# A change to a kernel

A Trainium2 kernel in raw Bass. Each change is traced through the code before it is run; then its result is given, and at the end why.

## The kernel

This version passes the check below. Parts that the changes do not touch are left out, as marked.

~~~python
from contextlib import ExitStack
import numpy as np
import concourse.bass as bass
from concourse import mybir
ALU = mybir.AluOpType
ACT = mybir.ActivationFunctionType
F32 = mybir.dt.float32
I32 = mybir.dt.int32
BF16 = mybir.dt.bfloat16
AX_X = mybir.AxisListType.X
P = 128
D = 256
C = 2
# ... lines 14 to 16 left out
RING = 12
LEAD = 8
G = 7
# ... lines 20 to 24 left out
BIG = 1.0e6
LOWEST = -3.0e38
class Link:
    def __init__(self, eng, sem, per, i):
        self.eng, self.sem, self.per, self.n, self.i = eng, sem, per, 0, i
    def __call__(self, ins):
        self.n += 1
        ins.then_inc(self.sem, 1)
        self.eng.wait_ge(self.sem, self.i * self.per + self.n)
    def close(self):
        assert self.n == self.per, (self.n, self.per)
def build(nc, a, out):
    x, src, dst, ew = a["x"], a["src"], a["dst"], a["edge_weight"]
    N, E = x.shape[0], src.shape[0]
    NT = -(-N // P)
    NS = NT // 2
    LAST = N - (NT - 1) * P
    ET = -(-E // P)
    EC = -(-ET // P)
# ... lines 44 to 47 left out
    TW = EC * P + SLOTS + 1
# ... lines 49 to 51 left out
    assert NT % (2 * G) == 0 and STEP_SLOTS % RING == 0 and TAIL
    with ExitStack() as ctx:
# ... lines 54 to 57 left out
        def sem(name):
            return ctx.enter_context(nc.semaphore(name))
        def dram(name, shape, dt=F32):
            return nc.dram_tensor(name, shape, dt, kind="Internal").ap()
        xn_dram = dram("xn_dram", (NT * P, D))
        pair_dram = dram("pair_dram", (NT * P, 2 * D))
        tile_ends_dram = dram("tile_ends_dram", (2, EC, P))
        bounds_dram = dram("bounds_dram", (NT, 2), I32)
        resident = sb("resident", [P, C * NT * P])
        h0T = resident[:, :].rearrange("p (c n) -> p c n", c=C)
        srcT = sb("srcT", [P, TW])
        dstT = sb("dstT", [P, TW])
        ewT = sb("ewT", [P, TW])
        msg = [sb(f"msg{s}", [P, D]) for s in range(RING)]
        sel = [sb(f"sel{s}", [P, P]) for s in range(RING)]
        src_stage = [sb(f"src_stage{h}", [P, SLOTS + 1], I32) for h in range(2)]
        rem_msg = sb("rem_msg", [P, D])
        rem_sel = sb("rem_sel", [P, P])
        rem_src = sb("rem_src", [P, 1], I32)
        bounds = sb("bounds", [1, 2 * NT], I32)
# ... lines 78 to 84 left out
        wqkvT = sb("wqkvT", [P, C, QC * P])
        mixW = sb("mixW", [P, QC, P])
        wresT = sb("wresT", [P, 4, D])
        w1T = sb("w1T", [P, C, D])
        w2T = sb("w2T", [P, C, D])
# ... lines 90 to 97 left out
        h0_sums = sb("h0_sums", [P, C, NT])
        route_w = sb("route_w", [P, NT])
        work = sb("work", [P, 11072])
        def view(base, at, *shape):
            n = 1
            for s in shape:
                n *= s
            v = base[:, at:at + n]
            if len(shape) == 2:
                v = v.rearrange("p (a b) -> p a b", b=shape[1])
            if len(shape) == 3:
                v = v.rearrange("p (a b c) -> p a b c", b=shape[1], c=shape[2])
            return v
        banks = [psum(f"bank{b}", [P, 512]) for b in range(5)]
        qkv = psum("qkv", [P, 3, 2, 2, P])
        agg = banks[3:5]
# ... lines 114 to 136 stand in the diff
                for c in range(EC):
                    n = min(P, FULL - c * P)
                    sp.dma_start(t[:n, c, :], arr[c * P * P:(c * P + n) * P].rearrange("(p j) -> p j", j=P)
                                 ).then_inc(rows_landed, 16)
                    if n < P:
                        sp.dma_start(t[n:n + 1, c, :TAIL], arr[FULL * P:E].rearrange("(p j) -> p j", p=1)
                                     ).then_inc(rows_landed, 16)
            sp.wait_ge(ends_out, 2)
            for k in range(2):
                sp.dma_start(tile_ends_dram[k], endsT[:EC, k, :]).then_inc(ends_stored, 16)
            sp.wait_ge(ends_stored, 32)
            sp.dma_start(ends_bc[:NT], tile_ends_dram.rearrange("k c j -> k (c j)").partition_broadcast(NT)
                         ).then_inc(ends_landed, 16)
            sp.wait_ge(bounds_ready, 1)
            sp.dma_start(bounds_dram, lohi_i[:NT]).then_inc(bounds_stored, 16)
            sp.wait_ge(bounds_stored, 16)
            sp.dma_start(bounds[:, :], bounds_dram.rearrange("t k -> (t k)").rearrange("(a n) -> a n", a=1)
                         ).then_inc(bounds_landed, 16)
        def params_act(act):
            def load(dst_ap, src_ap):
                act.dma_start(dst_ap, src_ap).then_inc(params_landed, 16)
            load(wqkvT[:, :, :], a["wqkvT"][2].rearrange("(c p) o -> p c o", p=P))
            act.wait_ge(consts_ready, 9)
            for g in range(4):
                load(mixW[32 * g:32 * g + 32, :, 32 * g:32 * g + 32], a["w_pw"][g])
            load(wresT[:, :, :], a["wresT"].rearrange("(c p) o -> p c o", p=P))
            load(w1T[:, :, :], a["W1T"].rearrange("(c p) o -> p c o", p=P))
            load(w2T[:, :, :], a["W2T"].rearrange("(c p) o -> p c o", p=P))
            load(b2_row[:, :], a["b2"].partition_broadcast(P))
            load(bres_row[:, :], a["b_res"].partition_broadcast(P))
            load(wr_row[:, :], a["wr"].partition_broadcast(P))
            load(b1_col, a["b1"])
            load(br_col, a["br"].partition_broadcast(P))
            load(eps_col, a["eps"].partition_broadcast(P))
            load(gam, a["gamma"])
            load(bet, a["beta"])
            load(wdw, a["w_dw"][2])
        n_params = 1 + 4 + 3 + 3 + 3 + 3
        def tables_pool(pool):
            g = nc.gpsimd
            g.iota(iota[:, :], [[1, P]], base=0, channel_multiplier=0,
                   allow_small_or_imprecise_dtypes=True).then_inc(consts_ready, 1)
            g.iota(tile_col[:, :], [[P, NT]], base=0, channel_multiplier=0,
                   allow_small_or_imprecise_dtypes=True).then_inc(consts_ready, 1)
            g.iota(iota_m, [[1, EC * P]], base=0, channel_multiplier=0,
                   allow_small_or_imprecise_dtypes=True).then_inc(consts_ready, 1)
            g.iota(thr, [[0, 1]], base=0, channel_multiplier=P,
                   allow_small_or_imprecise_dtypes=True).then_inc(consts_ready, 1)
            g.memset(zeros[:, :], 0.0).then_inc(consts_ready, 1)
            g.memset(ones[:, :], 1.0).then_inc(consts_ready, 1)
            pool.wait_ge(consts_ready, 6)
            g.affine_select(out=ident[:, :], in_=zeros[:, :], compare_op=ALU.not_equal, fill=1.0, base=0,
                            pattern=[[-1, P]], channel_multiplier=1).then_inc(consts_ready, 1)
            g.affine_select(out=below[:, :], in_=ones[:, :], compare_op=ALU.is_gt, fill=0.0, base=0,
                            pattern=[[1, P]], channel_multiplier=-1).then_inc(consts_ready, 1)
            g.memset(mixW[:, :, :], 0.0).then_inc(consts_ready, 1)
        N_CONST = 9
        def counted(eng, s, reg, by=1):
            eng.wait_ge(s, eng.snap(reg, min_val=1, max_val=1 << 20))
# ... lines 196 to 210 stand in the diff
            v.tensor_reduce(ends[:, 0, :], rows[:, 1], AX_X, ALU.max)
            v.tensor_reduce(ends[:, 1, :], rows[:, 1], AX_X, ALU.min).then_inc(ends_ready, 1)
            for k in range(2):
                dve.wait_ge(ends_turned, k + 1)
                v.tensor_copy(endsT[:EC, k, :], banks[k][0:EC, 0:P]).then_inc(ends_out, 1)
            for k in range(3 * EC):
# ... lines 217 to 222 stand in the diff
            link(v.tensor_tensor(tmp_m[:NT], tmp_m[:NT], iota_m[:NT], ALU.add))
            v.tensor_reduce(lohi[:NT, 0:1], tmp_m[:NT], AX_X, ALU.min)
            link(v.tensor_scalar(lohi[:NT, 3:4], thr[:NT], float(P - 1), None, ALU.add))
            link(v.tensor_scalar(tmp_m[:NT], ends_bc[:NT, 1, :], lohi[:NT, 3:4], None, ALU.is_le))
            link(v.scalar_tensor_tensor(tmp_m[:NT], iota_m[:NT], 1.0, tmp_m[:NT], ALU.add, ALU.mult))
            v.tensor_scalar(lohi_i[:NT, 0:1], lohi[:NT, 0:1], float(ET), None, ALU.min)
            link(v.tensor_reduce(lohi[:NT, 2:3], tmp_m[:NT], AX_X, ALU.max))
# ... lines 230 to 236 stand in the diff
            for k in range(3 * EC):
                if k < 2:
                    pe.wait_ge(ends_out, k + 1)
                if k >= 3:
                    pe.wait_ge(table_col, k - 2)
                nc.tensor.transpose(banks[k % 3][:, 0:P], rows[:, k // EC, k % EC, :], ident[:, :]
                                    ).then_inc(row_turned, 1)
        def load_ln_exp(act):
# ... lines 245 to 252 stand in the diff
        ln_in, ln_out, h0_ready = sem("ln_in"), sem("ln_out"), sem("h0_ready")
        h0_turned, h0T_ready, gram_used = sem("h0_turned"), sem("h0T_ready"), sem("gram_used")
        gram_done = sem("gram_done")
        norm_link = sem("norm_link")
        NG = NT // G
        qkv_flat = qkv[:, :, :, :, :].rearrange("p a b c d -> p a (b c d)")
        turn_bank = [banks[0][:, 0:D], banks[1][:, 0:D], banks[2][:, 0:D], banks[3][:, 0:D],
# ... lines 260 to 264 left out
        def norm_cols(h):
            pair = [view(st[h], 56 + 16 * q, 2, 8)[:, :, 0:G] for q in range(3)]
            return pair + [st[h][:, 104 + 8 * q:104 + 8 * q + G] for q in range(4)]
# ... lines 268 to 271 left out
        def node_rows(t, first, n):
            if isinstance(first, int):
                r = t[first * P:(first + n) * P, :]
            else:
                r = t[bass.ds(first * P, n * P), :]
            return r.rearrange("(t p) d -> p t d", p=P)
        def norm_sync(sp):
# ... lines 279 to 311 stand in the diff
                var, y, t, num, den, ln, s0 = norm_cols(h)
                dve.wait_ge(x_landed[h], landed)
                for k in range(G - 1):
                    v.bn_stats(stats[:, k], xb[h][:, k])
                v.bn_stats(stats[:, G - 1], xb[h][:, G - 1]).then_inc(stats_ready, 1)
                if isinstance(g, int):
                    dve.wait_ge(stats_ready, g + 1)
                else:
                    counted(dve, stats_ready, stats_turn)
                for k in range(G - 1):
                    v.bn_aggr(mv[:, k], stats[:, k])
                link(v.bn_aggr(mv[:, G - 1], stats[:, G - 1]))
                v.tensor_scalar(var[:, 0], mv[:, :, 1], LN_EPS, None, ALU.add)
# ... lines 325 to 332 stand in the diff
                link(v.tensor_tensor(t[:, 1], var[:, 0], y[:, 0], ALU.mult))
                v.scalar_tensor_tensor(num, t[:, 0], float(D) ** 0.5, y[:, 0], ALU.mult, ALU.mult)
                link(v.scalar_tensor_tensor(s0, t[:, 1], float(D) ** -0.5, y[:, 1], ALU.mult, ALU.mult))
                link(v.tensor_scalar(num, num, 1e-15, BALL, ALU.max, ALU.min))
                link(v.tensor_scalar(den, num, -1.0, 1.0, ALU.mult, ALU.add))
                link(v.reciprocal(den, den))
                v.scalar_tensor_tensor(num, num, 1.0, den, ALU.add, ALU.mult).then_inc(ln_in, 1)
# ... lines 340 to 385 stand in the diff
            def step(g, h, first):
                for k in range(G):
                    pe.wait_ge(h0_ready, g * G + (k + 1))
                    if not first:
                        pe.wait_ge(h0T_ready, g * G + (k + 1 - G))
                    for c in range(C):
                        ins = nc.tensor.transpose(turn_bank[k][:, c * P:(c + 1) * P], hb[h][:, k, c * P:(c + 1) * P],
                                                  ident[:, :])
                    ins.then_inc(h0_turned, 1)
                    for c in range(C):
                        ins = nc.tensor.matmul(gram[:, c * D:(c + 1) * D], hb[h][:, k, c * P:(c + 1) * P], hb[h][:, k],
# ... lines 397 to 404 stand in the diff
                             skip_group_check=True).then_inc(gram_done, 1)
        gsb = view(work, 0, C, D)
        gw = view(work, 512, C, QC * P)
        bn_t = view(work, 2048 + 64, 64)
        gram_read, gw_done, gw_read, stat_done, bn_ready = (
            sem("gram_read"), sem("gw_done"), sem("gw_read"), sem("stat_done"), sem("bn_ready"))
        bn_link, bn_var_ready, bn_seed = sem("bn_link"), sem("bn_var_ready"), sem("bn_seed")
        bn_y = bn_t[:, 32:38]
        def bn_scalar(act):
            link = Link(act, act_bn_link, 1, 0)
            act.wait_ge(bn_var_ready, 1)
            link(nc.scalar.activation(bn_t[:, 40:46], bn_t[:, 16:22], ACT.Ln))
            nc.scalar.activation(bn_y, bn_t[:, 40:46], ACT.Exp, scale=-0.5).then_inc(bn_seed, 1)
        act_bn_link = sem("act_bn_link")
        gw_banks = [[banks[0][:, :], banks[1][:, 0:D]], [banks[2][:, :], banks[3][:, 0:D]]]
        def bn_vector(dve):
            v = nc.vector
            link = Link(dve, bn_link, 10, 0)
            mean, hm, t1, t2 = bn_t[:, 0:2], bn_t[:, 8:14], bn_t[:, 16:22], bn_t[:, 24:30]
            for h in range(2):
                dve.wait_ge(xn_stored[h], 16 * (NG // 2))
            dve.wait_ge(h0T_ready, NT)
            dve.wait_ge(gram_used, NT)
            link(v.tensor_reduce(mean, h0_sums[:, :, :], AX_X, ALU.add))
            v.tensor_scalar(mean, mean, 1.0 / N, None, ALU.mult)
            dve.wait_ge(gram_done, 1)
            v.tensor_scalar(gsb[:, :, :], gram.rearrange("p (c d) -> p c d", c=C), 1.0 / N, None, ALU.mult
# ... lines 432 to 437 left out
            for c in range(C):
# ... lines 439 to 452 left out
            link.close()
        def bn_tensor(pe):
            pe.wait_ge(gram_read, 1)
            pe.wait_ge(params_landed, 16 * n_params)
            pe.wait_ge(h0T_ready, NT)
            for c in range(C):
                for part, (o, n) in enumerate(((0, 512), (512, 256))):
                    for b in range(C):
                        ins = nc.tensor.matmul(gw_banks[c][part], gsb[:, b, c * P:(c + 1) * P], wqkvT[:, b, o:o + n],
                                               start=(b == 0), stop=(b == C - 1))
            ins.then_inc(gw_done, 1)
            pe.wait_ge(gw_read, 1)
            for q in range(QC):
                for c in range(C):
                    nc.tensor.matmul(banks[4][:, q:q + 1], gw[:, c, q * P:(q + 1) * P], ones[:, 0:1],
                                     start=(c == 0), stop=(c == C - 1))
                for c in range(C):
                    ins = nc.tensor.matmul(banks[4][:, 8 + q:9 + q], wqkvT[:, c, q * P:(q + 1) * P],
                                           bn_t[:, c:c + 1], start=(c == 0), stop=(c == C - 1))
            ins.then_inc(stat_done, 1)
        xin = [view(work, D * h, D) for h in range(2)]
        xnin = [view(work, 512 + D * h, D) for h in range(2)]
        h2T = view(work, 1024, QC, 2 * P)
        rk = view(work, 2560, 512)
        vs = view(work, 3072, 512)
        v_raw = view(work, 3584, 512)
        rq = view(work, 9408, 512)
        om = view(work, 4096, 512)
        outT = view(work, 4608, 4, P)
        ft = [view(work, 5120 + D * h, D) for h in range(2)]
        sup = [view(work, 5632 + D * h, D) for h in range(2)]
        supT = view(work, 6144, C, 2 * P)
        gT = view(work, 6656, C, 2 * P)
        u_row = view(work, 7168, D)
        x2b = [view(work, 7424 + D * h, D) for h in range(2)]
        pair = [view(work, 7936, 2, D), view(work, 10176, 2, D)]
        sq_ts = view(work, 8448, QC * P).bitcast(BF16)
        sq_t = view(work, 10688, QC * P // 2).bitcast(BF16).rearrange("p (k c) -> p k c", c=P)
        sq_om = view(work, 8448, D).bitcast(BF16)
        sq_ft = [view(work, 8832 + P * h, P).bitcast(BF16) for h in range(2)]
        mix_s = [view(work, 9216 + 64 * h, 64) for h in range(2)]
# ... lines 494 to 501 left out
        pair_s = view(work, 9344, 64)
# ... lines 503 to 547 left out
        def main_sync(sp):
            def load_xn(i, h):
                after(sp, sup_ready, i * 2 + (h - 1))
                sp.dma_start(xnin[h], row_range(xn_dram, i * (2 * P) + h * P, P)).then_inc(xnin_landed[h], 16)
            def load_x(j, h, n=P):
                after(sp, out_ready, j * 2)
                sp.dma_start(xin[h][:n], row_range(x, j * (2 * P) + h * P, n)).then_inc(xin_landed[h], 16)
            def store(j, h, n=P):
                sp.wait_ge(out_ready, j * 2 + (h + 1))
                sp.dma_start(row_range(pair_dram, j * (2 * P) + h * P, P), pair[h].rearrange("p a d -> p (a d)")
                             ).then_inc(pair_stored[h], 16)
                sp.dma_start(row_range(out, j * (2 * P) + h * P, n), pair[h][:n, 0]).then_inc(base_stored[h], 16)
            sp.wait_ge(bn_ready, 1)
            load_xn(0, 0)
            load_xn(0, 1)
            def step(i):
                load_xn(i, 0)
                load_x(i - 1, 0)
                load_xn(i, 1)
                load_x(i - 1, 1)
                store(i - 1, 0)
                store(i - 1, 1)
# ... lines 570 to 576 left out
        def main_pool(pool):
            pool.wait_ge(table_col, 3 * EC)
            pool.wait_ge(bounds_landed, 16)
            for h in range(2):
                pool.wait_ge(xn_stored[h], 16 * (NG // 2))
# ... lines 582 to 610 left out
        def main_scalar(act):
            s = nc.scalar
            def mix_norms(i, h):
# ... lines 614 to 616 left out
                s.activation(sq_ts, qkv.rearrange("p r i s c -> p (r i s c)"),
                             ACT.Square, accum_out=nsq[h][:, 1:2]).then_inc(nsq_ready, 1)
            def mix_s_seed(i, h, link):
                act.wait_ge(nsq_ready, i * 2 + (h + 1))
                link(s.activation(s_t[h], nsq[h], ACT.Ln, bias=tiny_col))
                s.activation(s_y[h], s_t[h], ACT.Exp, scale=-0.5).then_inc(s_seed, 1)
            def mix_v(i, h):
# ... lines 624 to 626 left out
                s.activation(vs, v_in, ACT.Identity, scale=s_col[h], bias=att_eps_col).then_inc(vs_ready, 1)
# ... lines 628 to 630 left out
            def mix_n3(i, h, link):
# ... lines 632 to 634 left out
                s.activation(n3_y[h], n3_t[h], ACT.Exp, scale=-0.5).then_inc(n3_ready, 1)
# ... lines 636 to 643 left out
            def mix_n4_seed(i, link):
                link(mix_n4(i, 1))
                link(s.activation(n4_t, n4sq, ACT.Ln, bias=tiny_col))
                s.activation(n4_y, n4_t, ACT.Exp, scale=-0.5).then_inc(n4_ready, 1)
            def mix_exp(i):
                act.wait_ge(n4c_ready, i + 1)
                s.activation(e4, n4, ACT.Exp, scale=-2.0).then_inc(th_ready, 1)
            def tail_var_seed(j, link):
                act.wait_ge(var2_ready, j + 1)
                link(s.activation(tail_t, tail_var, ACT.Ln))
                s.activation(tail_y, tail_t, ACT.Exp, scale=-0.5).then_inc(var2_seed, 1)
            def tail_supT(j, h):
                act.wait_ge(sup_turned, j * 2 + (h + 1))
                after(act, w1_done, j)
                s.activation(supT[:, :, h * P:(h + 1) * P], banks[SUP_BANK[h]][:, 0:D].rearrange("p (c n) -> p c n", c=C),
                             ACT.Copy).then_inc(supT_ready, 1)
# ... lines 660 to 665 left out
            def mix_h2(i, q):
                after(act, s2_done, i * 2)
                act.wait_ge(h1_done, i * 3 + (q + 1))
                for e in range(2):
                    k = 2 * q + e
                    ins = s.activation(h2T[:, k], banks[H1_BANK[q]][:, e * D:(e + 1) * D], ACT.Relu,
                                       scale=bn_a[:, k:k + 1], bias=bn_b[:, k:k + 1])
                ins.then_inc(h2_ready, 1)
            def step(i, j):
                mix = Link(act, act_mix_link, 6, i)
                tail = Link(act, act_tail_link, 3, j)
                if j is not None:
                    mix_n4_seed(j, tail)
                    tail_supT(j, 0)
                    tail_supT(j, 1)
                    mix_exp(j)
                mix_norms(i, 0)
                mix_s_seed(i, 0, mix)
                if j is not None:
                    tail_g1(j)
                mix_v(i, 0)
                mix_norms(i, 1)
                mix_s_seed(i, 1, mix)
                mix_n3(i, 0, mix)
                mix_outT(i, 0)
                if j is not None:
                    tail_var_seed(j, tail)
                    tail.close()
                mix_v(i, 1)
                mix_n4(i, 0)
                last = isinstance(i, int) and i == NS - 1
                if not last:
                    mix_h2(i + 1, 0)
                    mix_h2(i + 1, 1)
                mix_n3(i, 1, mix)
                mix_outT(i, 1)
                mix.close()
                if not last:
                    mix_h2(i + 1, 2)
# ... lines 705 to 721 left out
        def main_vector(dve, stats_turn):
# ... lines 723 to 755 left out
            def rem_more(i, h):
                lo, hi = edge_range(h)
                with dve.If(lo + (SLOTS + 1) < hi):
                    with dve.Fori(lo + (SLOTS + 1), hi) as m:
                        dve.wait_ge(rem_used, dve.snap(rem, min_val=1, max_val=1 << 20))
                        v.tensor_scalar(rem_src[:, :], srcT[:, bass.ds(m, 1)], 0.0, None, ALU.add)
# ... lines 762 to 808 left out
            def combine(j, h, link):
# ... lines 810 to 816 left out
                if isinstance(j, int):
                    dve.wait_ge(stats_ready, NG + 2 * j + h + 1)
                else:
                    counted(dve, stats_ready, stats_turn)
# ... lines 821 to 826 left out
            def tail_out(j, h, link):
# ... lines 828 to 832 left out
                v.tensor_scalar(route_w[:, bass.ds(j * 2 + h, 1)], tail_acc[:, h:h + 1], br_col, None, ALU.add
                                ).then_inc(out_ready, 1)
            def step(i, j):
                mix = Link(dve, mix_link, MIX_LINKS, i)
                tail = Link(dve, tail_link, TAIL_LINKS, j)
                last = isinstance(i, int) and i == NS - 1
                lo = edge_range(0)[0]
                for k in range(STEP_SLOTS):
# ... lines 841 to 852 left out
                    if j is not None:
# ... lines 854 to 869 left out
                    for h in range(2):
                        if k == DVE_AT["scale"][h]:
# ... lines 872 to 878 left out
                        if k == DVE_AT["c"][h]:
                            mix_c(i, h, mix)
                        if k == DVE_AT["ft"][h]:
                            mix_ft(i, h)
                    if k == DVE_AT["sup"][0]:
                        take_sup(i, 0)
                mix.close()
                if j is not None:
                    tail.close()
            start_tile(0, 0)
            lo = edge_range(0)[0]
            for k in range(LEAD):
                edge(0, k, lo)
            step(0, None)
            step(1, 0)
            dve.reg_mov(stats_turn, NG + 3)
            with dve.Fori(2, NS - 1) as i:
                step(i, i - 1)
            step(NS - 1, NS - 2)
            take_sup(NS - 1, 1)
            tail = Link(dve, tail_link, TAIL_LINKS, NS - 1)
# ... lines 900 to 907 left out
            tail.close()
        def main_tensor(pe):
            te = nc.tensor
            rem = pe.alloc_register("rem_t")
            pe.reg_mov(rem, 1)
            def edge(i, k):
# ... lines 914 to 918 left out
                te.matmul(agg[h][:, 0:D], sel[q][:, :], msg[q][:, :], start=(k % SLOTS == 0), stop=False,
# ... lines 920 to 931 left out
            def mix_h1(i, q):
# ... lines 933 to 938 left out
                for e in range(2):
                    k = 2 * q + e
                    for c in range(C):
                        ins = te.matmul(banks[H1_BANK[q]][:, e * D:(e + 1) * D], wqkvT[:, c, k * P:(k + 1) * P],
                                        h0T[:, c, bass.ds(i * (2 * P), 2 * P)], start=(c == 0), stop=(c == C - 1))
# ... lines 944 to 952 left out
            def mix_outT(i, j, h):
                pe.wait_ge(om_ready, i * 2 + (h + 1))
                if h == 0 and j is not None:
# ... lines 956 to 962 left out
            def mix_ft(i, j, h):
                pe.wait_ge(outT_ready, i * 2 + (h + 1))
                if h == 0 and j is not None:
                    pe.wait_ge(w2_read, j * 2 + 1)
                if h == 1:
                    if isinstance(i, int) and i == NS - 1:
# ... lines 969 to 975 left out
            def tail_supT(j, h):
                pe.wait_ge(sup_ready, j * 2 + (h + 1))
                pe.wait_ge(ft_read if h else outT_ready, j * 2 + 2)
                for c in range(C):
                    ins = te.transpose(banks[SUP_BANK[h]][:, c * P:(c + 1) * P], sup[h][:, c * P:(c + 1) * P], ident[:, :])
                ins.then_inc(sup_turned, 1)
            def tail_w1(j):
                pe.wait_ge(supT_ready, j * 2 + 2)
                if isinstance(j, int) and j == NS - 1:
# ... lines 985 to 987 left out
                for m in range(C):
                    for c in range(C):
                        ins = te.matmul(banks[W1_BANK][:, m * D:(m + 1) * D], w1T[:, c, m * P:(m + 1) * P], supT[:, c],
                                        start=(c == 0), stop=(c == C - 1))
                ins.then_inc(w1_done, 1)
            def tail_w2(j, h):
                pe.wait_ge(g1_ready, j + 1)
                for c in range(C):
                    ins = te.matmul(banks[W2_BANK[h]][:, 0:D], gT[:, c, h * P:(h + 1) * P], w2T[:, c],
                                    start=(c == 0), stop=(c == C - 1))
                ins.then_inc(w2_done, 1)
            def step(i, j):
                for k in range(STEP_SLOTS):
                    edge(i, k)
                    if k % SLOTS == SLOTS - 1:
                        end_tile(i, k // SLOTS)
                    if j is not None:
                        for h in range(2):
                            if k == PE_AT["supT"][h]:
                                tail_supT(j, h)
                        if k == PE_AT["w1"]:
                            tail_w1(j)
                        for h in range(2):
                            if k == PE_AT["w2"][h]:
                                tail_w2(j, h)
                    for h in range(2):
                        if k == PE_AT["qkv"][h]:
                            mix_qkv(i, h)
                        if k == PE_AT["outT"][h]:
                            mix_outT(i, j, h)
                        if k == PE_AT["ft"][h]:
                            mix_ft(i, j, h)
                    for q in range(3):
                        if k == PE_AT["h1"][q] and not (isinstance(i, int) and i == NS - 1):
                            mix_h1(i + 1, q)
            pe.wait_ge(bn_ready, 1)
            te.matmul(agg[0][:, 0:1], zeros[:, :], zeros[:, 0:1], start=True, stop=True).then_inc(slot_used, RING)
            te.matmul(agg[0][:, 0:1], zeros[:, :], zeros[:, 0:1], start=True, stop=True).then_inc(rem_used, 1)
            for q in range(3):
                mix_h1(0, q)
            step(0, None)
            step(1, 0)
            with pe.Fori(2, NS - 1) as i:
                step(i, i - 1)
            step(NS - 1, NS - 2)
# ... lines 1033 to 1038 left out
        at = lambda n, w: resident[:, n:n + w]
        wm, vv, flag, gt, eq, pre, incl, selm = (at(100 * q, NT) for q in range(8))
        rank_i, r_i, q_i = (at(800 + 100 * q, NT).bitcast(I32) for q in range(3))
        r_f, q_f, tok = (at(1100 + 100 * q, NT) for q in range(3))
        bits = at(1400, BITS).bitcast(I32)
# ... lines 1044 to 1046 left out
        m_i, cand_i, inc_i = (c.bitcast(I32) for c in col[7:10])
# ... lines 1048 to 1050 left out
        ids = at(1900, QW).bitcast(I32)
# ... lines 1052 to 1075 left out
        def route_vector(dve):
            v = nc.vector
            link = Link(dve, route_link, 20, 0)
# ... lines 1079 to 1091 left out
            with dve.Fori(0, BITS) as b:
                step = Link(dve, bit_link, 4, b)
                step(v.tensor_tensor(cand_i, m_i, bits[:, bass.ds(b, 1)], ALU.bitwise_or))
                step(v.tensor_scalar(flag, vv, cand_i.bitcast(F32), None, ALU.is_ge))
                v.tensor_reduce(cnt, flag, AX_X, ALU.add).then_inc(cnt_ready, 1)
                dve.wait_ge(tot_done, b + 2)
                step(v.tensor_scalar(inc_i, banks[0][:, 0:1], kcol, bits_f[:, bass.ds(b, 1)], ALU.is_ge, ALU.mult))
                step(v.tensor_tensor(m_i, m_i, inc_i, ALU.bitwise_or))
# ... lines 1100 to 1117 left out
            with dve.Fori(0, NS) as i:
                for h in range(2):
                    dve.wait_ge(hot_used, i * 2 + (h + 1))
                    v.tensor_scalar(hot_r[h], iota[:, :], r_f[:, bass.ds(i * 2 + h, 1)], None, ALU.is_equal)
                    v.tensor_scalar(hot_q[h], iota[:, 0:QW], q_f[:, bass.ds(i * 2 + h, 1)],
                                    tok[:, bass.ds(i * 2 + h, 1)], ALU.is_equal, ALU.mult).then_inc(hot_ready, 1)
# ... lines 1124 to 1126 left out
            link.close()
        def route_tensor(pe):
# ... lines 1129 to 1132 left out
            with pe.Fori(0, BITS) as b:
# ... lines 1134 to 1144 left out
            with pe.Fori(0, NS) as i:
# ... lines 1146 to 1182 left out
        def ffn_pool(pool):
# ... lines 1184 to 1210 left out
            pool.reg_mov(stage, 3)
            with pool.Fori(0, (GN - 3) // 2) as u:
# ... lines 1213 to 1221 left out
        def ffn_scalar(act):
            s = nc.scalar
            def turned(g, f):
                act.wait_ge(x_turned, g + 1)
                after(act, hid_done, g * 4 - 4)
                s.activation(xT[f].rearrange("p c n -> p (c n)"), banks[0][:, :], ACT.Copy).then_inc(xT_ready, 1)
# ... lines 1228 to 1237 left out
            turned(0, 0)
            for g in range(2):
                hidden(g)
                turned(g + 1, 1 - g)
            with act.Fori(1, GN // 2) as u:
                for f in range(2):
                    hidden(u * 2 + f)
                    turned(u * 2 + (f + 1), 1 - f)
            hidden(GN - 1)
        def ffn_vector(dve):
            v = nc.vector
            def stage(g, f):
                if not (isinstance(g, int) and g < 2):
                    dve.wait_ge(scattered[f], g * 16 - 16 * f)
                v.tensor_copy(id_stage[f], ids[:, bass.ds(g * 2, 2)]).then_inc(ids_staged, 1)
            def weigh(g, f):
                dve.wait_ge(pair_landed[f], g * 16 + (32 - 16 * f))
                link = Link(dve, w_link, 2, g)
# ... lines 1256 to 1274 left out
            with dve.Fori(0, (GN - 3) // 2) as u:
# ... lines 1276 to 1287 left out
        def ffn_tensor(pe):
            te = nc.tensor
            def turn(g, f):
                pe.wait_ge(pair_landed[f], g * 16 + (32 - 16 * f))
                after(pe, xT_ready, g)
                for c in range(C):
# ... lines 1294 to 1297 left out
            def hidden(g, f):
                pe.wait_ge(xT_ready, g + 1)
                for q in range(4):
                    after(pe, hid_read, g * 4 + (q - 3))
                    for e in range(2):
                        k = 2 * q + e
                        for c in range(C):
                            ins = te.matmul(hid_banks[q][:, e * D:(e + 1) * D], fw1[:, c, k * P:(k + 1) * P], xT[f][:, c],
                                            start=(c == 0), stop=(c == C - 1))
# ... lines 1307 to 1323 left out
            with pe.Fori(1, GN // 2) as u:
                for f in range(2):
                    hidden(u * 2 + f, f)
                    turn(u * 2 + (f + 1), 1 - f)
                    project(u * 2 + f)
            hidden(GN - 1, 0)
# ... lines 1330 to 1341 stand in the diff
        @block.scalar
        def _(act):
            params_act(act)
            norm_scalar(act)
            bn_scalar(act)
            main_scalar(act)
# ... lines 1348 to 1350 left out
        def _(dve):
            tables_vector(dve)
            stats_turn = dve.alloc_register("stats_turn")
            dve.reg_mov(stats_turn, 1)
            norm_vector(dve, stats_turn)
            bn_vector(dve)
            main_vector(dve, stats_turn)
            route_vector(dve)
# ... lines 1359 to 1365 stand in the diff
            route_tensor(pe)
            ffn_tensor(pe)
def kernel(**inputs):
    import concourse.bacc as bacc
    from concourse.bass_utils import run_bass_kernel_spmd
    A = {k: np.ascontiguousarray(v) for k, v in inputs.items()}
# ... lines 1372 to 1402 left out
~~~

## The check

Each version is built for the chip and then run in the instruction-level simulator with its race detector on. The run must end, and the outputs must be finite and agree with the reference within bounds. A version can fail by a data race, a semaphore race, a deadlock, NaN or inf, wrong values, a read of memory that it has not written, or a refusal by the build. The simulator fills memory that was never written with NaN and refuses most reads of bytes that still belong to an earlier tile.

## Change 1, to the kernel above

~~~diff
--- before.py
+++ after.py
@@ -114,23 +114,24 @@
         params_landed = sem("params_landed")
         consts_ready = sem("consts_ready")
         block = ctx.enter_context(nc.Block())
-        rows = view(resident, 0, 3, EC, P)
-        ends_bc = view(resident, 5000, 2, EC * P)
-        iota_m = view(resident, 5000 + 2 * EC * P, EC * P)
-        tmp_m = view(resident, 5000 + 3 * EC * P, EC * P)
-        ends = view(resident, 12000, 2, EC)
-        endsT = view(resident, 12100, 2, P)
-        lohi = view(resident, 12400, 4)
-        lohi_i = view(resident, 12410, 2).bitcast(I32)
-        thr = view(resident, 12420, 1)
+        rows = view(resident, NT * P - 3 * EC * P, 3, EC, P)
+        ends_bc = view(resident, C * NT * P - 2 * EC * P, 2, EC * P)
+        iota_m = view(resident, C * NT * P - 3 * EC * P, EC * P)
+        tmp_m = view(resident, C * NT * P - 4 * EC * P, EC * P)
+        assert 6 * G * P <= NT * P - 4 * EC * P
+        ends = view(msg[0], 0, 2, EC)
+        endsT = view(msg[1], 0, 2, P)
+        lohi = view(msg[2], 0, 4)
+        lohi_i = view(msg[3], 0, 2).bitcast(I32)
+        thr = view(msg[4], 0, 1)
         rows_clear, rows_landed, rows_float = sem("rows_clear"), sem("rows_landed"), sem("rows_float")
         row_turned, table_col = sem("row_turned"), sem("table_col")
         ends_ready, ends_turned, ends_out, ends_stored, ends_landed = (
             sem("ends_ready"), sem("ends_turned"), sem("ends_out"), sem("ends_stored"), sem("ends_landed"))
         bounds_ready, bounds_stored, bounds_landed = sem("bounds_ready"), sem("bounds_stored"), sem("bounds_landed")
-        table_link = sem("table_link")
+        table_link, bounds_link = sem("table_link"), sem("bounds_link")
         n_row_loads = 3 * (EC + 1)
-        def tables_sync(sp):
+        def tables_load(sp):
             sp.wait_ge(rows_clear, 1)
             for k, arr in enumerate((src, dst, ew)):
                 t = rows[:, k] if k == 2 else rows[:, k].bitcast(I32)
@@ -196,15 +197,18 @@
             eng.reg_add(reg, reg, by)
         def tables_vector(dve):
             v = nc.vector
-            link = Link(dve, table_link, 7, 0)
-            v.memset(rows[:, 0].bitcast(I32), 0)
-            v.memset(rows[:, 1].bitcast(I32), int(BIG))
-            v.memset(rows[:, 2], 0.0).then_inc(rows_clear, 1)
-            v.memset(srcT[:, :], 0.0)
-            v.memset(dstT[:, :], -1.0)
+            link = Link(dve, table_link, 1, 0)
+            v.memset(rows[:, 0, EC - 1].bitcast(I32), 0)
+            v.memset(rows[:, 1, EC - 1].bitcast(I32), int(BIG))
+            v.memset(rows[:, 2, EC - 1], 0.0).then_inc(rows_clear, 1)
+            v.memset(srcT[:, EC * P:], 0.0)
+            v.memset(dstT[:, EC * P:], -1.0)
             v.memset(att_eps_col, ATT_EPS)
             v.memset(tiny_col, TINY)
-            link(v.memset(ewT[:, :], 0.0))
+            link(v.memset(ewT[:, EC * P:], 0.0))
+            link.close()
+        def tables_turn(dve):
+            v = nc.vector
             dve.wait_ge(rows_landed, 16 * n_row_loads)
             v.tensor_copy(rows[:, 0:2], rows[:, 0:2].bitcast(I32)).then_inc(rows_float, 1)
             dve.wait_ge(rows_float, 1)
@@ -217,6 +221,9 @@
                 dve.wait_ge(row_turned, k + 1)
                 v.tensor_copy((srcT, dstT, ewT)[k // EC][:, (k % EC) * P:(k % EC + 1) * P],
                               banks[k % 3][:, 0:P]).then_inc(table_col, 1)
+        def tables_bounds(dve):
+            v = nc.vector
+            link = Link(dve, bounds_link, 6, 0)
             dve.wait_ge(ends_landed, 16)
             dve.wait_ge(consts_ready, N_CONST)
             link(v.tensor_scalar(tmp_m[:NT], ends_bc[:NT, 0, :], thr[:NT], BIG, ALU.is_lt, ALU.mult))
@@ -230,7 +237,7 @@
             v.tensor_copy(lohi_i[:NT, 1:2], lohi[:NT, 2:3]).then_inc(bounds_ready, 1)
             link.close()
         def tables_tensor(pe):
-            pe.wait_ge(consts_ready, N_CONST)
+            pe.wait_ge(h0T_ready, 4 * G)
             pe.wait_ge(ends_ready, 1)
             for k in range(2):
                 nc.tensor.transpose(banks[k][0:EC, 0:P], ends[:, k, :], ident[:, :]).then_inc(ends_turned, 1)
@@ -245,8 +252,9 @@
             act.add_instruction(mybir.InstLoadActFuncSet(name=nc.get_next_instruction_name(), act_func_set_id=6,
                                                          engine=mybir.EngineType.Activation, ins=[], outs=[]))
         xb = [view(work, 1792 * h, G, D) for h in range(2)]
-        hb = [view(work, 3584 + 1792 * h, G, D) for h in range(2)]
-        st = [view(work, 7168 + 200 * h, 200) for h in range(2)]
+        xnb = [view(work, 3584 + 1792 * h, G, D) for h in range(2)]
+        hb = [view(work, 7168 + 1792 * h, G, D) for h in range(2)]
+        st = [view(work, 10752 + 150 * h, 150) for h in range(2)]
         x_landed = [sem(f"x_landed{h}") for h in range(2)]
         xlast_clear, s0_ready = sem("xlast_clear"), sem("s0_ready")
         xn_ready, xn_stored = sem("xn_ready"), [sem(f"xn_stored{h}") for h in range(2)]
@@ -279,33 +287,29 @@
             def load(g, h):
                 sp.dma_start(xb[h], node_rows(x, g * G, G)).then_inc(x_landed[h], 16)
             def store(g, h):
-                sp.wait_ge(xn_ready, g + 1)
-                sp.dma_start(node_rows(xn_dram, g * G, G), xb[h]).then_inc(xn_stored[h], 16)
+                sp.dma_start(node_rows(xn_dram, g * G, G), xnb[h]).then_inc(xn_stored[h], 16)
             load(0, 0)
             load(1, 1)
             with sp.Fori(0, NG // 2 - 2) as u:
                 for h in range(2):
+                    sp.wait_ge(xn_ready, u * 2 + (h + 1))
+                    load(u * 2 + (h + 2), h)
                     store(u * 2 + h, h)
-                sp.wait_ge(h0_ready, u * (2 * G) + 2 * G)
-                for h in range(2):
-                    sp.wait_ge(xn_stored[h], u * 16 + 16)
-                    load(u * 2 + (h + 2), h)
-            for h in range(2):
-                store(NG - 4 + h, h)
-            sp.wait_ge(xn_stored[0], 16 * (NG // 2 - 1))
-            sp.wait_ge(h0_ready, (NG - 3) * G)
+            sp.wait_ge(xn_ready, NG - 3)
             load(NG - 2, 0)
-            sp.wait_ge(xn_stored[1], 16 * (NG // 2 - 1))
-            sp.wait_ge(h0_ready, (NG - 2) * G)
+            store(NG - 4, 0)
+            sp.wait_ge(xn_ready, NG - 2)
             sp.dma_start(xb[1][:, 0:G - 1], node_rows(x, (NG - 1) * G, G - 1)).then_inc(x_landed[1], 16)
             sp.wait_ge(xlast_clear, 1)
             sp.dma_start(xb[1][0:LAST, G - 1], x[(NT - 1) * P:N, :]).then_inc(x_landed[1], 16)
-            store(NG - 2, 0)
-            store(NG - 1, 1)
+            store(NG - 3, 1)
+            for h in range(2):
+                sp.wait_ge(xn_ready, NG - 1 + h)
+                store(NG - 2 + h, h)
         stats_ready = sem("stats_ready")
         def norm_vector(dve, stats_turn):
             v = nc.vector
-            def step(g, h, landed):
+            def step(g, h, landed, before):
                 link = Link(dve, norm_link, NORM_LINKS, g)
                 stats = view(st[h], 0, G, 6)
                 mv = view(st[h], 42, G, 2)
@@ -325,8 +329,11 @@
                 v.tensor_scalar(var[:, 1], mv[:, :, 1], TINY, None, ALU.add).then_inc(var_ready, 1)
                 dve.wait_ge(rsqrt_seed, g + 1)
                 newton(v, link, y, var, t)
+                if before is not None:
+                    dve.wait_ge(xn_stored[h], before * 16)
+                    dve.wait_ge(h0_ready, before * (2 * G) + (h - 1) * G)
                 for k in range(G):
-                    ins = v.tensor_scalar(xb[h][:, k], xb[h][:, k], mv[:, k, 0:1], y[:, 0, k:k + 1],
+                    ins = v.tensor_scalar(xnb[h][:, k], xb[h][:, k], mv[:, k, 0:1], y[:, 0, k:k + 1],
                                           ALU.subtract, ALU.mult)
                 ins.then_inc(xn_ready, 1)
                 v.tensor_tensor(t[:, 0], var[:, 1], y[:, 1], ALU.mult)
@@ -340,46 +347,72 @@
                 dve.wait_ge(ln_out, g + 1)
                 v.scalar_tensor_tensor(s0, ln, 0.5, s0, ALU.mult, ALU.mult).then_inc(s0_ready, 1)
                 link.close()
-            with dve.Fori(0, NG // 2 - 1) as u:
-                step(u * 2, 0, u * 16 + 16)
-                step(u * 2 + 1, 1, u * 16 + 16)
-            dve.wait_ge(xn_stored[1], 16 * (NG // 2 - 1))
-            dve.wait_ge(h0_ready, (NG - 2) * G)
+            step(0, 0, 16, None)
+            step(1, 1, 16, None)
+            step(2, 0, 32, 1)
+            step(3, 1, 32, 1)
+            step(4, 0, 48, 2)
+            tables_turn(dve)
+            step(5, 1, 48, 2)
+            tables_bounds(dve)
+            dve.reg_mov(stats_turn, 7)
+            with dve.Fori(3, NG // 2 - 1) as u:
+                step(u * 2, 0, u * 16 + 16, u)
+                step(u * 2 + 1, 1, u * 16 + 16, u)
             v.memset(xb[1][:, G - 1], 0.0).then_inc(xlast_clear, 1)
-            step(NG - 2, 0, 16 * (NG // 2))
-            step(NG - 1, 1, 16 * (NG // 2 + 1))
+            step(NG - 2, 0, 16 * (NG // 2), NG // 2 - 1)
+            step(NG - 1, 1, 16 * (NG // 2 + 1), NG // 2 - 1)
         def norm_scalar(act):
             turned = act.alloc_register("turned")
             act.reg_mov(turned, 1)
             load_ln_exp(act)
-            def step(g, h, used):
-                var, y, t, num, den, ln, s0 = norm_cols(h)
+            def rsqrt_table(g, h):
+                var, y, t = norm_cols(h)[:3]
                 link = Link(act, act_norm_link, 1, g)
                 act.wait_ge(var_ready, g + 1)
                 link(nc.scalar.activation(t, var, ACT.Ln))
                 nc.scalar.activation(y, t, ACT.Exp, scale=-0.5).then_inc(rsqrt_seed, 1)
                 link.close()
+            def log(g, h):
+                num, den, ln, s0 = norm_cols(h)[3:]
                 act.wait_ge(ln_in, g + 1)
                 nc.scalar.activation(ln, num, ACT.Ln).then_inc(ln_out, 1)
-                act.wait_ge(s0_ready, g + 1)
-                if used is not None:
-                    act.wait_ge(gram_used, used)
+            def scale(g, h, k):
+                s0 = norm_cols(h)[6]
+                if k == 0:
+                    act.wait_ge(s0_ready, g + 1)
+                    if not (isinstance(g, int) and g < 2):
+                        act.wait_ge(gram_used, g * G - G)
+                nc.scalar.activation(hb[h][:, k], xnb[h][:, k], ACT.Copy, scale=s0[:, k:k + 1]).then_inc(h0_ready, 1)
+            def copy(g, k):
+                counted(act, h0_turned, turned)
+                for c in range(C):
+                    ins = nc.scalar.activation(h0T[:, c, bass.ds((g * G + k) * P, P)],
+                                               turn_bank[k][:, c * P:(c + 1) * P],
+                                               ACT.Copy, accum_out=h0_sums[:, c, bass.ds(g * G + k, 1)])
+                ins.then_inc(h0T_ready, 1)
+            def step(g, h):
+                rsqrt_table(g + 1, 1 - h)
                 for k in range(G):
-                    nc.scalar.activation(hb[h][:, k], xb[h][:, k], ACT.Copy, scale=s0[:, k:k + 1]
-                                         ).then_inc(h0_ready, 1)
-                for k in range(G):
-                    counted(act, h0_turned, turned)
-                    for c in range(C):
-                        ins = nc.scalar.activation(h0T[:, c, bass.ds((g * G + k) * P, P)],
-                                                   turn_bank[k][:, c * P:(c + 1) * P],
-                                                   ACT.Copy, accum_out=h0_sums[:, c, bass.ds(g * G + k, 1)])
-                    ins.then_inc(h0T_ready, 1)
-            step(0, 0, None)
-            step(1, 1, None)
-            with act.Fori(1, NG // 2) as u:
-                for h in range(2):
-                    step(u * 2 + h, h, u * (2 * G) + (h - 1) * G)
+                    copy(g, k)
+                    if k == 2:
+                        log(g + 1, 1 - h)
+                    if k >= G - 3:
+                        for m in range(2 * (k - (G - 3)), 2 * (k - (G - 3)) + 2):
+                            scale(g + 1, 1 - h, m)
+                scale(g + 1, 1 - h, G - 1)
+            rsqrt_table(0, 0)
+            log(0, 0)
+            for k in range(G):
+                scale(0, 0, k)
+            step(0, 0)
+            with act.Fori(0, NG // 2 - 1) as u:
+                step(u * 2 + 1, 1)
+                step(u * 2 + 2, 0)
+            for k in range(G):
+                copy(NG - 1, k)
         def norm_tensor(pe):
+            pe.wait_ge(consts_ready, N_CONST)
             for b in range(4):
                 nc.tensor.matmul(gram[:, b * P:(b + 1) * P], zeros[:, :], zeros[:, :], start=(b == 0), stop=False,
                                  skip_group_check=True)
@@ -397,8 +430,11 @@
                                                start=False, stop=False, skip_group_check=True)
                     ins.then_inc(gram_used, 1)
             step(0, 0, True)
-            step(1, 1, False)
-            with pe.Fori(1, NG // 2) as u:
+            for g in range(1, 4):
+                step(g, g % 2, False)
+            tables_tensor(pe)
+            pe.wait_ge(table_col, 3 * EC)
+            with pe.Fori(2, NG // 2) as u:
                 step(u * 2, 0, False)
                 step(u * 2 + 1, 1, False)
             nc.tensor.matmul(gram[:, 0:P], zeros[:, :], zeros[:, :], start=False, stop=True,
@@ -1330,12 +1366,12 @@
             project(GN - 1)
         @block.sync
         def _(sp):
-            tables_sync(sp)
             norm_sync(sp)
             main_sync(sp)
         @block.gpsimd
         def _(pool):
             tables_pool(pool)
+            tables_load(pool)
             main_pool(pool)
             route_pool(pool)
             ffn_pool(pool)
@@ -1359,7 +1395,6 @@
             ffn_vector(dve)
         @block.tensor
         def _(pe):
-            tables_tensor(pe)
             norm_tensor(pe)
             bn_tensor(pe)
             main_tensor(pe)
~~~

### Trace

1. Hunks in order.
- Hunk 1: `rows`, `ends_bc`, `iota_m`, `tmp_m` move to the ends of the two halves of `resident`; `ends`, `endsT`, `lohi`, `lohi_i`, `thr` move into `msg[0..4]`; new `bounds_link`; `tables_sync` renamed `tables_load`.
- Hunk 2: memsets narrowed to chunk `EC - 1` and columns `EC * P:`; `table_link` per 1; `tables_turn` split off.
- Hunk 3: `tables_bounds` with `bounds_link` per 6.
- Hunk 4: `tables_tensor` waits `h0T_ready >= 4 * G`; banks 0 to 2.
- Hunk 5: new `xnb`; `hb`, `st` move in `work`; `st` shrinks to 150.
- Hunk 6: `norm_sync` reloads `xb` on `xn_ready`, stores from `xnb`.
- Hunks 7, 8: the normalise writes `xnb` behind `xn_stored` and `h0_ready`; six unrolled steps; `xlast_clear` memset loses two waits; ScalarE is software-pipelined.
- Hunks 9, 10: TensorE waits `consts_ready`, runs steps 0 to 3, then the tables, then waits `table_col`.
- Hunks 11, 12: `tables_load` goes to the Pool queue.

2. Shapes in `work` (floats). `xb` 0..3583, `xnb` 3584..7167, `hb` 7168..10751, `st` 10752..11051, below 11072. `norm_cols` reaches 104 + 24 + 7 = 135, below 150. `endsT` is 2 × 128 = 256 = D and fills `msg[1]` exactly.

3. Link counts. `tables_vector` holds one `link`, per 1. `tables_bounds` holds `is_lt`, `add`, `thr` add, `is_le`, `scalar_tensor_tensor`, `tensor_reduce` max: six, per 6. Together 7, the old constant. `act_norm_link` is called once per `rsqrt_table(g)` for g = 0..NG−1 in order. `stats_turn` is set to 7 and trip u = 3 starts at g = 6, needing `stats_ready >= 7`.

4. Narrowed memsets. Rows are loaded in full for every c with n = P; the memset covers chunk EC−1 alone. `n_row_loads = 3 * (EC + 1)` counts one tail load per array, so exactly one chunk is partial, the last. Columns below `EC * P` of `srcT`, `dstT`, `ewT` are written by the 3·EC `tensor_copy` instructions before `table_col` reaches 3·EC.

5. Do the moved tables collide with `h0T`? ScalarE writes node columns (g·G + k)·P in both halves. `rows` begins at NT·P − 3·EC·P of half 0, `tmp_m` at NT·P − 4·EC·P of half 1. The assert keeps groups 0..5 below both. `copy(g)` needs `h0_turned` of group g. Groups 4 and up are turned only after `pe.wait_ge(table_col, 3 * EC)`, which follows every `row_turned`, so `rows` is dead. Group 6 needs `h0_ready` from `scale(6)`, which waits `s0_ready >= 7`, incremented by VectorE step 6, behind `tables_bounds`. The last link there is on the reduce of `tmp_m`, and `ends_bc` and `iota_m` are read in linked instructions. Both halves are closed.

6. PSUM banks 0 to 2. `tables_tensor` waits `h0T_ready >= 28`, so ScalarE has read all of group 3's `turn_bank`. Step 4 writes them again only after `table_col >= 3 * EC`, the completion of VectorE's last bank read. `ident` is covered by the `consts_ready` wait now heading `norm_tensor`.

7. Deadlock around `tables_turn`? It runs after VectorE step 4 and waits `ends_turned`, which needs `h0T_ready >= 28`. ScalarE `step(3)` runs `rsqrt_table(4)`, `log(4)` and `scale(4, ·)` between the copies of group 3. These need `var_ready >= 5`, `ln_in >= 5`, `s0_ready >= 5` (all from VectorE step 4) and `gram_used >= 21` (TensorE step 2). VectorE step 4 needs `h0_ready >= 2·14 − 7 = 21` and `xn_stored[0] >= 32`, both earlier. Then ScalarE blocks at `var_ready >= 6` until VectorE leaves `tables_turn`, which no longer needs ScalarE. On Pool, `ends_out >= 2` comes from `tables_turn`, `bounds_ready` from `tables_bounds`; no cycle forms.

8. `xb` reload. Load g+2 into `xb[h]` waits `xn_ready >= g + 1`. The readers of `xb[h]` are `bn_stats` (waited through `stats_ready`) and the seven `tensor_scalar`; the increment sits on the last, on a queue that the Trainium skill, "PSUM — Partial Sum Buffer", gives as strict FIFO. ScalarE now reads `xnb` only. On `x_landed[h]` one load is in flight at a time, except the final pair on `x_landed[1]`, waited at the full 16·(NG/2 + 1).

9. `xnb` rewrite. Step g = 2u + h waits `xn_stored[h] >= 16u` (u stores of parity h, groups up to g−2) and `h0_ready >= (2u + h − 1)·G = (g − 1)·G`, all scales through group g−2. For g = 2: 16 and 7. For g = 3: 16 and 14. The next store on `xn_stored[h]` needs `xn_ready >= g + 1`, after this wait, so no other increment can meet it. `st[h]` is rewritten at the start of step g: `stats`, `mv`, `var` were last read by ScalarE before `rsqrt_seed`, `num` before `ln_out`. `s0` is read by `scale(g−2)` and written after the `h0_ready` wait. `hb[h]` waits `gram_used >= (g−1)·G`, TensorE's last read of group g−2.

10. The `xlast_clear` memset. It follows step NG−3 (h = 1) on VectorE and writes `xb[1][:, G - 1]`. The last reader of those bytes is `tensor_scalar(xnb[h][:, k], xb[h][:, k], ...)` with k = G−1, which increments `xn_ready`. The removed waits were `xn_stored[1]` and `h0_ready`. Does VectorE still wait on something behind that read? After it come `link(v.tensor_tensor(t[:, 1], ...))` and further links: each waits for a later VectorE instruction to complete, on the FIFO queue. Also `dve.wait_ge(ln_out, g + 1)` follows `ln_in`, incremented by a later VectorE instruction. The write is ordered after the read. The load of group NG−3 into those bytes was waited through `x_landed[1]`. The load `xb[1][:, 0:G - 1]` touches other columns, and the load into `xb[1][0:LAST, G - 1]` waits `xlast_clear`.

11. Small tables in `msg[0..4]`. First writers: `thr` by the Pool `iota`, `ends` by the two reduces, `endsT` by `tensor_copy`, `lohi` columns 0, 2, 3 and `lohi_i` before use. Later `msg` writes come from `main_pool`, whose lines are left out. Pool waits `ends_stored`, `bounds_stored`, `table_col` and `bounds_landed` first, and `bounds_ready` is VectorE's last table instruction, so all five views are dead by then.

12. `tables_load` on Pool. The Trainium skill, "DMA: Bandwidth & Descriptors", allows plain DMAs from GpSimd and warns that two DMAs on one queue are unordered; each dependent DMA here has its wait (`ends_stored >= 32`, `bounds_stored >= 16`). No DMA casts: I32 views meet I32 sources. Rows are contiguous 512-byte runs. `ends_bc` is written after `ends_stored`, away from `iota_m` and `tmp_m`.

13. Later `work` users. `gsb` and `gw` overlay `xb`; `bn_vector` waits `xn_stored`, `h0T_ready >= NT`, `gram_used >= NT`. `main_sync` waits `bn_ready`, after those, before writing over `xnb` or `hb`.

14. Weighing. No step reached a failure, by count, by cycle or by overlap. The riskiest new access is the memset of `xb[1][:, G - 1]` without its two waits, closed by the links and `dve.wait_ge(ln_out, g + 1)` of step NG−3. Next are the tables inside `h0T`, closed by the assert, `table_col` and `s0_ready`. The assert cannot be evaluated, since N and E are not printed; a residual risk is a race or a build refusal. The forecast is a pass.

Verdict before the run: it passes the check (chance of passing: 72 in 100).

### Result

The version failed with a data race.

~~~text
RaceCondition: Single-core race (core 0)
READ(bounds) without proper synchronization with prior op WRITE(bounds) that updates bounds_landed to 16, but this READ only waited on bounds_landed >= 0. The prior op is SDMA packets on SWDGE queue 0 (qPoolDynamic) engines 0,1,2,3,4,5,6,7,8,9,10,11,12,13,14,15 (#46 on engine 0).
Prior Instruction I-274 :  PL DMACopy wait:S[bounds_stored]>=16 out=[dt.int32@bounds_set:[[196, 1], [14, 14], [1, 14]]] in=[dt.int32@bounds_dram_set:[[14, 14], [1, 1], [1, 14]]] queue=qPoolDynamic mode=Copy oob_is_err=True cce_op=AluOpType.bypass single_packet=False ant_dge_precooked=False  update:S[bounds_landed]+=16
Current Instruction I-2644 : DVE TensorLoad out=[R[DVE_lo0]] in=[dt.int32@bounds_set:[[196, 1], [1, 1]]] 
~~~

## Trying a fix

The message names a VectorE `TensorLoad` of `bounds` (I-2644) that waited on `bounds_landed >= 0`, against the DMA on `qPoolDynamic` (I-274) that adds 16. Step 11 of the trace checks only Pool's wait. Before the change, `tables_sync` issued this DMA from SP ahead of every x load, so VectorE's `x_landed` waits could stand for it. Calling `tables_load` in the gpsimd block removed that ordering: VectorE increments `bounds_ready`, Pool then stores and reloads, and no printed VectorE wait covers the landing before `edge_range`. A repair can put the full count of 16 before that read. `bn_vector` is the place, as it precedes `main_vector` and likely `bn_ready`. TensorE likely reads `bounds` too in its left-out remainder code, so `main_tensor` gets the wait as well.

~~~diff
--- before.py
+++ after.py
@@ -462,4 +462,5 @@
             dve.wait_ge(h0T_ready, NT)
             dve.wait_ge(gram_used, NT)
+            dve.wait_ge(bounds_landed, 16)
             link(v.tensor_reduce(mean, h0_sums[:, :, :], AX_X, ALU.add))
             v.tensor_scalar(mean, mean, 1.0 / N, None, ALU.mult)
@@ -1058,4 +1059,5 @@
                             mix_h1(i + 1, q)
             pe.wait_ge(bn_ready, 1)
+            pe.wait_ge(bounds_landed, 16)
             te.matmul(agg[0][:, 0:1], zeros[:, :], zeros[:, 0:1], start=True, stop=True).then_inc(slot_used, RING)
             te.matmul(agg[0][:, 0:1], zeros[:, :], zeros[:, 0:1], start=True, stop=True).then_inc(rem_used, 1)
~~~

VectorE and TensorE now wait for the only increment of `bounds_landed`, 16, before their main phase. Pool needs only `bounds_ready` and its own DMAs to reach it, so no cycle can form, and the count is never exceeded. The same wait orders VectorE after the DMA reads of `endsT` and `lohi_i` in `msg`. The remaining risk is a fault in the left-out main code that this race hid; a pass is likely. Chance of passing: 86 in 100.

The patched version passed the check.

The run confirms that the patched version passes; it was not run on a chip. The patch cures the fault and keeps the Pool queue. VectorE's wait stands earlier than its first read of `bounds`, in `main_vector`, needs. That TensorE reads `bounds` is a guess at left-out lines, and neither wait was run alone. The forecast's "Pool needs only `bounds_ready` and its own DMAs" is false: `tables_load` also waits `rows_clear` and `ends_out`, both from VectorE before `tables_bounds`.

## Why change 1 failed

A reader must be ordered behind the DMA's full count, unless a wait on a later DMA of the same queue covers it: by the Trainium skill, "DMA: Bandwidth & Descriptors", only 16 means that all data landed. By that page a semaphore write lands after the same engine's earlier writes, which likely made the later `x` loads protect the read before.

The order is missing on a chip too. NT is 98 and NG is 14, so eight norm steps lie in between; whether a stale `lo` is ever read there is not run.

The trace in hindsight. Step 12 said "each dependent DMA here has its wait (`ends_stored >= 32`, `bounds_stored >= 16`)". That is true, but it checked only DMA against DMA. No step listed the engines that read what the moved DMAs write. Step 11 saw Pool wait on `bounds_landed` and used it only for the `msg` views.

The printed code gave the lead: `tables_sync(sp)` left its place ahead of `norm_sync(sp)`, and `main_vector` calls `edge_range(0)` with no wait on `bounds_landed` printed. The body of `edge_range` is left out, so this deserved an open suspicion ranked first in step 14.

Step 1 miscounts: the diff has eleven hunks; the tenth moves `tables_load`, the eleventh drops `tables_tensor(pe)`. The `consts_ready` wait at the head of `norm_tensor` stands in the eighth hunk. Step 13 names the wrong buffers: the printed loads of `main_sync` write `xin` and `xnin`, floats 0 to 1023 of `work`, which lie over `xb[0]`, not over `xnb` or `hb`. Step 9 says that `stats`, `mv` and `var` were last read by ScalarE before `rsqrt_seed`. ScalarE reads only `var` of these, and VectorE reads `mv` and `var` after `rsqrt_seed`; VectorE also rewrites them, and its own queue and links keep that order. Step 7 puts all of `rsqrt_table(4)`, `log(4)` and `scale(4, ·)` between the copies of group 3, but `rsqrt_table(4)` runs before them and the last three `scale` calls after them. None of these slips has a part in the failure.

To carry over. When a block of DMAs moves to another issuing queue, list every engine that reads each destination and find its wait on that DMA's own semaphore, or a chain of waits that puts the read behind that DMA's full count. A reader formerly covered by waiting on a later DMA of the old queue loses that cover.
